# A change to a kernel

A Trainium2 kernel in raw Bass. Each change is traced through the code before it is run; then its result is given, and at the end why.

## The inputs

From the reference program:

~~~python
kernel_name = 'mk_gnn_ffn_d4_gnn_r16_22e692'
~~~

The reference program's inputs, by name, type and shape:

~~~text
x: float32 [3125, 256]
src: int32 [50000]
dst: int32 [50000]
edge_attr_256: float32 [50000, 256]
L0_gnn_W: float32 [256, 8, 32]
L0_gnn_att_src: float32 [8, 32]
L0_gnn_att_dst: float32 [8, 32]
L0_gnn_bias: float32 [256]
L0_ffn_gate_w: float32 [256, 16]
L0_ffn_gate_b: float32 [16]
L0_ffn_w1: float32 [16, 256, 512]
L0_ffn_b1: float32 [16, 512]
L0_ffn_w2: float32 [16, 512, 256]
L0_ffn_b2: float32 [16, 256]
L0_ffn_gamma: float32 [256]
L0_ffn_beta: float32 [256]
L1_gnn_W: float32 [8, 256, 32]
L1_gnn_a_src: float32 [8, 32]
L1_gnn_a_dst: float32 [8, 32]
L1_ffn_Wr: float32 [256, 8]
L1_ffn_br: float32 [8]
L1_ffn_W1: float32 [8, 256, 512]
L1_ffn_b1: float32 [8, 512]
L1_ffn_W2: float32 [8, 512, 256]
L1_ffn_b2: float32 [8, 256]
L1_ffn_gamma: float32 [256]
L1_ffn_beta: float32 [256]
L2_gnn_W1: float32 [256, 8, 32]
L2_gnn_a_src1: float32 [8, 32]
L2_gnn_a_dst1: float32 [8, 32]
L2_gnn_b1: float32 [256]
L2_gnn_W2: float32 [256, 1, 256]
L2_gnn_a_src2: float32 [1, 256]
L2_gnn_a_dst2: float32 [1, 256]
L2_gnn_b2: float32 [256]
L2_ffn_W_gat: float32 [256, 16]
L2_ffn_att_src: float32 [4, 4]
L2_ffn_att_dst: float32 [4, 4]
L2_ffn_b_gat: float32 [16]
L2_ffn_ln_gamma: float32 [16]
L2_ffn_ln_beta: float32 [16]
L2_ffn_W1: float32 [4, 256, 512]
L2_ffn_b1: float32 [4, 512]
L2_ffn_W2: float32 [4, 512, 256]
L2_ffn_b2: float32 [4, 256]
L2_ffn_edge_index: int32 [2, 65536]
L3_gnn_Wq: float32 [256, 256]
L3_gnn_bq: float32 [256]
L3_gnn_Wk: float32 [256, 256]
L3_gnn_bk: float32 [256]
L3_gnn_Wv: float32 [256, 256]
L3_gnn_bv: float32 [256]
L3_gnn_We: float32 [256, 256]
L3_gnn_Ws: float32 [256, 256]
L3_gnn_bs: float32 [256]
L3_ffn_Wr: float32 [256, 8]
L3_ffn_br: float32 [8]
L3_ffn_W1: float32 [8, 256, 256]
L3_ffn_b1: float32 [8, 256]
L3_ffn_g1: float32 [8, 256]
L3_ffn_be1: float32 [8, 256]
L3_ffn_m1: float32 [8, 256]
L3_ffn_v1: float32 [8, 256]
L3_ffn_W2: float32 [8, 256, 256]
L3_ffn_b2: float32 [8, 256]
L3_ffn_g2: float32 [8, 256]
L3_ffn_be2: float32 [8, 256]
L3_ffn_m2: float32 [8, 256]
L3_ffn_v2: float32 [8, 256]
L3_ffn_Wo: float32 [8, 256, 256]
L3_ffn_bo: float32 [8, 256]
~~~

## The kernel

This version passes the check below. Parts that the changes do not touch are left out, as marked.

~~~python
import math
from contextlib import ExitStack
import numpy as np
import concourse.bass as bass
from concourse import mybir
F32 = mybir.dt.float32
BF16 = mybir.dt.bfloat16
I32 = mybir.dt.int32
U32 = mybir.dt.uint32
ALU = mybir.AluOpType
ACT = mybir.ActivationFunctionType
AX = mybir.AxisListType
P = 128
N_NODES = 3125
D = 256
DC = D // P
NT = -(-N_NODES // P)
NPAD = NT * P
LAST = N_NODES - (NT - 1) * P
N_EDGES = 50000
HEADS = 8
C = D // HEADS
ROW = D + HEADS
STEPS = (N_EDGES + NT * (P - 1)) // P + 1
BATCH = 8
SLOTS = 4
# ... lines 27 to 37 left out
NEG = -1.0e30
UN = 5
assert NT % UN == 0
CK = 16
NCK = STEPS // CK
GR = 4
MOE_E = 16
MOE_R = 4
PIECES = 3
MOE_T = (2 * NPAD + MOE_E * (P - 1)) // P
HC = C + 1
HW = HEADS * HC
RW = HW + HEADS
# ... lines 51 to 60 left out
    def sb(self, name, shape, dt=F32):
        return self.stack.enter_context(self.nc.sbuf_tensor(f"{self.name}_{name}", shape, dt))
    def psum(self, name, shape, dt=F32):
        return self.stack.enter_context(self.nc.psum_tensor(f"{self.name}_{name}", shape, dt))
    def sem(self, name):
        return self.stack.enter_context(self.nc.semaphore(f"{self.name}_{name}"))
class Chain:
    def __init__(self, eng, sem):
        self.eng, self.sem, self.n = eng, sem, 0
# ... lines 70 to 84 left out
def over_partitions(ap, n=P):
    return ap.partition_broadcast(n)
# ... lines 87 to 112 left out
def edge_schedule(nc, K, x_in, src, dst):
    G4 = 4
    KP = STEPS // G4
# ... lines 116 to 118 left out
    with Phase(nc, "sched") as ph:
# ... lines 120 to 141 left out
        part = ph.sb("part", [KP, G4, NT])
# ... lines 143 to 150 left out
        rows = ph.sb("rows", [KP, G4, 2, P])
        ids = ph.sb("ids", [KP, G4, P])
        valid = ph.sb("valid", [KP, G4, P])
        rel = ph.sb("rel", [KP, G4, P])
        rel1 = ph.sb("rel1", [KP, G4, P])
        rel_b = ph.sb("rel_b", [KP, G4, P], BF16)
# ... lines 157 to 162 left out
        cut = ph.sb("cut", [KP, G4, 2, P], BF16)
        ps_off = ph.psum("ps_off", [P, NT])
        ps_tab = ph.psum("ps_tab", [P, STEPS])
        pads, ld, made, dv, offs, rdy = (ph.sem(s) for s in ("pads", "ld", "made", "dv", "offs", "rdy"))
# ... lines 167 to 176 left out
        with nc.Block() as block:
# ... lines 178 to 235 left out
            def _(dve):
# ... lines 237 to 308 left out
                head = ends[:, 0, 0:STEPS].rearrange("h (c k) -> h c k", k=CK)
# ... lines 310 to 349 left out
def norm_and_transpose(nc, K, name, y, xn, xnT, norm=True):
# ... lines 351 to 354 left out
        stats_done, var_ready, std_ready, dv, xn_ready, turned, kept = (
            ph.sem(s) for s in ("stats_done", "var_ready", "std_ready", "dv", "xn_ready", "turned", "kept"))
# ... lines 357 to 388 left out
class TileNorm:
    def __init__(self, nc, ph, y, xn, xnT, eps, groups, depth, ident):
        self.nc, self.y, self.xn, self.xnT, self.eps, self.groups, self.ident = nc, y, xn, xnT, eps, groups, ident
# ... lines 392 to 394 left out
        self.stats_done, self.var_ready, self.std_ready, self.dv, self.xn_ready, self.turned, self.kept = (
            ph.sem("norm_" + s) for s in ("stats_done", "var_ready", "std_ready", "dv", "xn_ready", "turned", "kept"))
# ... lines 397 to 402 left out
    def rows(self, dve, g):
        ts = self.groups[g]
        at = slice(ts[0], ts[-1] + 1)
# ... lines 406 to 411 left out
    def root(self, act, g):
        at = slice(self.groups[g][0], self.groups[g][-1] + 1)
# ... lines 414 to 426 left out
class Kept:
    def __init__(self, nc, stack):
        def sb(name, shape, dt=F32):
            return stack.enter_context(nc.sbuf_tensor(name, shape, dt))
        self.x = sb("x", [P, NT, D])
        self.ident = sb("ident", [P, P])
        self.ones = sb("ones", [P, P])
        self.col = sb("col", [P, P])
        self.row = sb("row", [P, 1])
# ... lines 436 to 453 left out
        self.rel_rows = nc.dram_tensor("rel_rows", (STEPS, P), BF16, kind="Internal").ap()
def norm_project(nc, K, name, y, xn, xnT, norm, w_view, att, att_heads, h_rows, adp, own):
    with Phase(nc, name) as ph:
# ... lines 457 to 461 left out
        rest = ph.sb("rest", [P, NT, HEADS])
        nt = TileNorm(nc, ph, y, xn, xnT, 1e-5, NORM_GROUPS, AHEAD + 1, K.ident[:])
        ps = [ph.psum(f"ps{u}", [P, D + 2 * HEADS]) for u in range(UN)]
        w_in, w_ready, dv, projected, h_kept, stored, ones_set = (
            ph.sem(s) for s in ("w_in", "w_ready", "dv", "projected", "h_kept", "stored", "ones_set"))
        with nc.Block() as block:
# ... lines 468 to 487 left out
            def _(dve):
# ... lines 489 to 502 left out
                for a in range(2):
                    to = w[:, :, D + a * HEADS:D + (a + 1) * HEADS]
                    frm = red[:, a] if att_heads == HEADS else red[:, a].to_broadcast([P, DC, HEADS])
# ... lines 506 to 536 left out
            def _(act):
# ... lines 538 to 541 left out
                for t in range(NT):
# ... lines 543 to 548 left out
                    nc.scalar.copy(h[:, t, HW:RW + HEADS], ps[t % UN][:, D:D + 2 * HEADS]).then_inc(h_kept, 1)
def w_loads(w_view):
    return sum(len(w_view(c)) for c in range(DC)) + 2
class EdgeTerms:
    PER_CHUNK = 4
    WALKS = 4
    TILES = -(-N_EDGES // P)
    def __init__(self, walk, edge_attr, we, rows):
        own = self.PER_CHUNK * (NCK - 2)
        self.attr, self.we, self.rows = edge_attr, we, rows
        head = 2 if walk < self.WALKS - 1 else 1
        assert (self.WALKS - 1) * (2 + own) + own + 1 == self.TILES
        base = walk * (2 + own)
        self.first = base + (2 if head == 2 else 0)
        start = base if head == 2 else self.TILES - 1
        self.head = (start * P, min((start + head) * P, N_EDGES))
    def edges(self, c):
        start = (self.first + c * self.PER_CHUNK) * P
        return slice(start, start + self.PER_CHUNK * P)
# ... lines 568 to 604 stand in the diff
        z = ph.sb("z", [P, CK, HEADS])
        lg = ph.sb("lg", [P, 2, CK, HEADS])
        ad = ph.sb("ad", [P, CK, HEADS])
        last_max = ph.sb("last_max", [P, 2, CK, HEADS]) if loops else None
        local = ph.sb("local", [P, 2, P])
        placed = ph.sb("placed", [P, CK, 2])
        run = ph.sb("run", [HEADS, 2 * CK])
        top = ph.sb("top", [HEADS, 2, 2 * CK])
        top_c = ph.sb("top_c", [HEADS, 1])
        f = ph.sb("f", [HEADS, 1])
        f_diag = ph.sb("f_diag", [HEADS, HEADS])
        first_hot = ph.sb("first_hot", [HEADS, P])
        spread = ph.sb("spread", [HEADS, 2, CK, HEADS])
        init = ph.sb("init", [P, 2])
        fwd = ph.sb("fwd", [P, P])
        seg_max = ph.sb("seg_max", [P, P])
        x = ph.sb("x", [P, CK, HEADS])
# ... lines 622 to 650 stand in the diff
                for c in range(NCK):
                    for g in range(NG4):
# ... lines 653 to 663 stand in the diff
            @block.sync
            def _(sp):
                def head_view(buf, rows):
# ... lines 667 to 683 stand in the diff
                        sp.dma_start(to, frm).then_inc(ea_in[1], 16)
                    if c < NTERM:
                        if c >= 1:
# ... lines 687 to 767 stand in the diff
                        nc.vector.tensor_tensor(last_max[:, m], by_edge, bcast(K.last_t[:, bass.ds(c * CK, CK)], HEADS), ALU.mult)
                    nc.vector.tensor_tensor(x[:], lg[:, m], by_edge, ALU.subtract).then_inc(x_made, 1)
                def weigh(c, i, g):
                    if g == 0:
                        dve.wait_ge(p_made, c + 1)
                    dve.wait_ge(summed, c * CK + (GR * g + SUM0 - GR))
                    nc.vector.tensor_tensor(msg[:, g % 2, :, 0:HW].rearrange("p u (h c) -> p u h c", c=HC),
                                            stage[:, i % SL, g * GR:(g + 1) * GR, 0:HW].rearrange("p u (h c) -> p u h c", c=HC),
                                            bcast(ps_p[:, g * GR:(g + 1) * GR, :], HC), ALU.mult).then_inc(msg_built, 1)
                def rescale(c, blk):
                    dve.wait_ge(f_placed, c + 1)
                    dve.wait_ge(added, c * CK + GR)
                    to = acc[:, bass.ds(blk, 1), 0:HW].rearrange("p a (h c) -> p (a h) c", c=HC)
                    nc.vector.scalar_tensor_tensor(to, bcast(ps_f, HC), 1.0, to, ALU.add, ALU.mult).then_inc(scaled, 1)
                def adds(c, g, blks):
                    def add(u):
                        t = g * GR + u
                        if t == 0:
                            dve.wait_ge(scaled, c + 1)
                        dve.wait_ge(summed, c * CK + (t + 1 + SUM0))
                        dve.wait_ge(added, c * CK + (t + GR))
                        to = acc[:, bass.ds(blks[t], 1), :].rearrange("p a d -> p (a d)")
                        nc.vector.tensor_tensor(to, to, ps_sum[u][:], ALU.add).then_inc(added, 1)
                    return add
                def chunk(c, j, i, after):
                    weigh(c, i, 0)
# ... lines 794 to 813 stand in the diff
                nc.vector.memset(acc[:], 0.0).then_inc(cleared, 1)
                dve.wait_ge(cleared, 2)
# ... lines 816 to 830 stand in the diff
                    if not (isinstance(c, int) and c == 0):
                        act.wait_ge(summed, c * CK + (GR * g + GR + SUM0 - CK))
                    for u in range(GR):
                        t = c * CK + (g * GR + u)
                        ins = nc.scalar.activation(hot[:, g, u, :], K.col[:], ACT.Abs, bias=K.nrel_t[:, bass.ds(t, 1)])
                    ins.then_inc(hot_near, 1)
                    act.wait_ge(hot_near, c * NG4 + g + 1)
                    nc.scalar.activation(hot[:, g], hot[:, g], ACT.Relu, bias=K.ones[:, 0:1], scale=-1.0).then_inc(hot_built, 1)
                def last_maxima(c, m, g):
                    if loops:
                        act.wait_ge(summed, c * CK + (GR * g + SUM0 - GR))
                        nc.scalar.copy(msg[:, g % 2, :, HW:MW], last_max[:, m, g * GR:(g + 1) * GR, :]).then_inc(w_placed, 1)
                def rescaling(c, m):
                    act.wait_ge(topc_made, c + 1)
                    nc.scalar.activation(f[:], top_c[:], ACT.Exp, bias=top[:, 1 - m, 2 * CK - 1:2 * CK], scale=-1.0).then_inc(f_made, 1)
                def weights(c):
                    act.wait_ge(x_made, c + 1)
                    nc.scalar.activation(ps_p[:], x[:], ACT.Exp).then_inc(p_made, 1)
                def keep_turned(c, h):
                    act.wait_ge(ea_turned, 2 * c + (2 + h))
# ... lines 851 to 876 stand in the diff
                    ins = nc.scalar.copy(eaT[:, u, :, 0:n], ps_e[:].rearrange("p (u c e) -> p u c e", u=2, c=DC)[:, u, :, 0:n])
                ins.then_inc(eaT_kept, 1)
                act.wait_ge(e_made, 1)
                for u, n in enumerate(head_tiles):
                    ins = nc.scalar.copy(e_s[0:n, 1, u, :], ps_e[0:n, u * D:(u + 1) * D])
                ins.then_inc(e_kept, 1)
                rescaling(0, 0)
                edges_hot(0, 0)
# ... lines 885 to 891 left out
            def _(pe):
                def turn_attr(c, m, h, loaded, tiles=(P, P)):
                    if h == 0:
                        pe.wait_ge(ea_in[m], loaded)
                    if not (isinstance(c, int) and c < 0):
                        pe.wait_ge(e_kept, 2 * c + (1 + h))
# ... lines 898 to 907 left out
                def expand(c, m, blks):
                    pe.wait_ge(hotT_built, c + 1)
                    if not (isinstance(c, int) and c == 0):
                        pe.wait_ge(lg_made, c)
                    for u in range(CK):
                        last = nc.tensor.matmul(ps_ad[:, u].rearrange("p j h -> p (j h)"), hotT[:, u * P:(u + 1) * P],
                                                adp[:, bass.ds(blks[u], 1)].rearrange("p a j h -> p (a j h)"), start=True, stop=True)
# ... lines 915 to 921 stand in the diff
                def place_tops(c):
                    pe.wait_ge(tops_spread, c + 1)
                    for n in range(2):
                        last = nc.tensor.matmul(ps_init[:, n:n + 1], spread[:, n].rearrange("h k i -> h (k i)"), K.ones[0:HEADS, 0:1], start=True, stop=True)
                    last.then_inc(inits_made, 1)
                def turn_maxima(c):
                    pe.wait_ge(maxed, c + 1)
                    nc.tensor.transpose(maxT, seg_max[:], K.ident[:]).then_inc(max_turned, 1)
                def place_f(c):
                    pe.wait_ge(diag_made, c + 1)
                    nc.tensor.matmul(ps_f, first_hot[:], f_diag[:], start=True, stop=True).then_inc(f_placed, 1)
                def scatter(c, g, first=0, end=GR):
                    if first == 0:
                        pe.wait_ge(hot_built, c * NG4 + g + 1)
                        if loops:
                            pe.wait_ge(w_placed, c * NG4 + g + 1)
                        pe.wait_ge(msg_built, c * NG4 + g + 1)
                    for u in range(first, end):
                        pe.wait_ge(added, c * CK + (g * GR + u + 1))
# ... lines 941 to 970 stand in the diff
                pe.wait_ge(eaT_kept, 1)
                for u, n in enumerate(head_tiles):
                    for k in range(DC):
                        last = nc.tensor.matmul(ps_e[0:n, u * D:(u + 1) * D], eaT[:, u, k, 0:n], we[:, k, :], start=(k == 0), stop=(k == DC - 1))
# ... lines 975 to 988 stand in the diff
    _, ids = nc.values_load_multi_w_load_instructions(K.blk_row[0:1, bass.ds(c * CK, CK)], engines=(engine,), min_val=0, max_val=NT,
                                                            skip_runtime_bounds_check_because="edge_schedule counts the blocks that a step is past: 0 to NT whatever the edges are")
    return ids
def segment_softmax(nc, K, name, L):
    with Phase(nc, name) as ph:
        lt = ph.sb("lt", [P, RUNE])
        ft = ph.sb("ft", [P, RUNE])
# ... lines 996 to 1004 left out
        init = ph.sb("init", [P, 2])
# ... lines 1006 to 1008 left out
        ps_init = ph.psum("ps_init", [P, 2])
        packed, keyin, seg_made, seg_t, segw = (ph.sem(s) for s in ("packed", "keyin", "seg_made", "seg_t", "segw"))
        turned, lt_kept, dv, col_ready, row_ready, carry_ready, init_ready, maxed, turned2, L_less, ex = (
            ph.sem(s) for s in ("turned", "lt_kept", "dv", "col_ready", "row_ready", "carry_ready", "init_ready", "maxed", "turned2", "L_less", "ex"))
        groups = [range(g, min(g + PAIR, RUN)) for g in range(0, RUN, PAIR)]
        by_run = L[:].rearrange("p (k g) h -> p g k h", g=RUN)
        with nc.Block() as block:
            @block.sync
            def _(sp):
                for kk in range(KK):
                    sp.dma_start(keys[kk * HEADS:(kk + 1) * HEADS, :],
                                 over_partitions(K.keys_d[0, kk * RUNE:kk * RUNE + RUNE + 2], HEADS)).then_inc(keyin, 16)
            @block.tensor
            def _(pe):
# ... lines 1023 to 1030 left out
                for a in range(2):
                    if a:
                        pe.wait_ge(segw, 1)
                    nc.tensor.transpose(ps_seg[0:1, :], seg[:, a:a + 1], K.ident[:]).then_inc(seg_t, 1)
# ... lines 1035 to 1060 left out
            def _(dve):
# ... lines 1062 to 1078 left out
                for d in range(2):
                    frm, to, mask = (lt, ft, mask_f) if d == 0 else (ft, lt, mask_r)
# ... lines 1081 to 1102 left out
def aggregate_values(nc, K, name, L, accs, edge_rows):
# ... lines 1104 to 1109 left out
    with Phase(nc, name) as ph:
        stage = ph.sb("stage", [P, SLOTS, BATCH, D])
# ... lines 1112 to 1115 left out
        near, hot_built, weighed, far_weighed, w_placed, summed, zeroed, added = (
            ph.sem(s) for s in ("near", "hot_built", "weighed", "far_weighed", "w_placed", "summed", "zeroed", "added"))
        gathered = [ph.sem(f"gathered{m}") for m in range(SLOTS)]
        with nc.Block() as block:
# ... lines 1120 to 1127 left out
            def _(dve):
                nc.vector.memset(accs[0], 0.0).then_inc(zeroed, 1)
                def weigh(n):
                    dve.wait_ge(gathered[n % SLOTS], 16 * (n // SLOTS + 1))
                    if n >= 2:
                        dve.wait_ge(summed, (n - 2) * BATCH + NEAR)
                    weighted(nc.vector, msg, stage, n, near_part).then_inc(weighed, 1)
                def add(n, ids):
                    for u in range(BATCH):
                        q = n * BATCH + u
                        dve.wait_ge(summed, q + 1)
                        if q == 0:
                            dve.wait_ge(zeroed, 2)
                        if q >= 2:
                            dve.wait_ge(added, q - 1)
                        to = accs[u % 2][:, bass.ds(ids[n % 2 * BATCH + u], 1), :].rearrange("p a d -> p (a d)")
                        nc.vector.tensor_tensor(to, to, ps[u][:], ALU.add).then_inc(added, 1)
# ... lines 1145 to 1193 left out
        dv, inv_made, far = (ph.sem(s) for s in ("dv", "inv_made", "far"))
# ... lines 1195 to 1215 left out
def finish_gat(nc, K, name, acc, eps, bias, out, relu=False, add=True, own_rows=None, own=None):
# ... lines 1217 to 1224 left out
        dv, bias_in, own_in, to_exp, exp_made, inv_made, far = (
            ph.sem(s) for s in ("dv", "bias_in", "own_in", "to_exp", "exp_made", "inv_made", "far"))
# ... lines 1227 to 1301 left out
class Heads:
    def __init__(self, nc, ph, name, loops):
        self.rows = nc.dram_tensor(f"{name}_h_rows", (NPAD, RW), F32, kind="Internal").ap()
        self.adp = ph.sb(f"adp_{name}", [P, NT + 1, PIECES, HEADS], BF16)
        self.own = ph.sb(f"own_{name}", [P, NT, HEADS]) if loops else None
def gat_nodes(nc, K, name, heads, w_view, att, att_heads, src_x, norm=True):
# ... lines 1308 to 1311 left out
def gat_layer(nc, K, name, w_view, att, att_heads, eps, bias, part, relu=False, unused=None):
# ... lines 1313 to 1332 left out
GN = GT * P
HALF = GN // 2
NG = NT // GT
# ... lines 1336 to 1383 left out
        dv, gap_ready, exp_ready = ph.sem("dv"), ph.sem("gap_ready"), ph.sem("exp_ready")
# ... lines 1385 to 1412 left out
        dv, less, ex = ph.sem("dv"), ph.sem("less"), ph.sem("ex")
# ... lines 1414 to 1427 left out
def global_gates(nc, K, name, xnT, wr, br, capacity, gates, picked_w, picked):
    E = 8
    with Phase(nc, name) as ph:
# ... lines 1431 to 1438 left out
        row = ph.sb("row", [1, E + 2])
        ps = ph.psum("ps", [P, 64])
        w_in, dv, feat_ready, made, to_exp, ex, row_ready, spread = (
            ph.sem(n) for n in ("w_in", "dv", "feat_ready", "made", "to_exp", "ex", "row_ready", "spread"))
        with nc.Block() as block:
# ... lines 1444 to 1493 left out
            def _(act):
                for n in range(3):
                    act.wait_ge(to_exp, n + 1)
                    part = r[1][:] if n < 2 else r[1][:, 0:1]
                    nc.scalar.activation(part, part, ACT.Exp).then_inc(ex, 1)
class GatedRows:
    def __init__(self, nc, ph, gates, E, rows, acc, summed):
        self.nc, self.gates, self.E, self.rows, self.acc, self.summed = nc, gates, E, rows, acc, summed
# ... lines 1502 to 1505 left out
    def add(self, dve, r, tile, e):
        dve.wait_ge(self.summed, r + 2)
        row = self.b[:, bass.ds(e, 1), :].rearrange("p a d -> p (a d)")
        self.nc.vector.scalar_tensor_tensor(self.acc[:, tile, :], row, self.gates[:, tile, bass.ds(e, 1)], self.acc[:, tile, :],
                                            ALU.mult, ALU.add).then_inc(self.laid, 1)
        dve.wait_ge(self.laid, r + 1)
# ... lines 1512 to 1537 left out
def experts(nc, K, name, xnT, acc, gates, E, w1, b1, w2, func, F, picked=None, af=None, b2=None):
# ... lines 1539 to 1543 left out
    PER = 2 * NG
# ... lines 1545 to 1552 left out
        claimed, h_made, h_kept, y_done, added, pads_set = (ph.sem(n) for n in ("claimed", "h_made", "h_kept", "y_done", "added", "pads_set"))
# ... lines 1554 to 1669 left out
        at = ph.sb("at", [P, NT, E])
# ... lines 1671 to 1684 left out
        dv, gap_ready, exp_ready, both_made, counted = (ph.sem(s) for s in ("dv", "gap_ready", "exp_ready", "both_made", "counted"))
# ... lines 1686 to 1759 left out
        sent = [ph.sem(f"sent{g}") for g in range(NT // UN)]
        b_in, turned, kept, made, added = (ph.sem(n) for n in ("b_in", "turned", "kept", "made", "added"))
# ... lines 1762 to 1946 left out
        added = ph.sem("added")
# ... lines 1948 to 2002 left out
        var_ready, std_ready, dv, scaled, rows_made, far, placed, summed = (
            ph.sem(s) for s in ("var_ready", "std_ready", "dv", "scaled", "rows_made", "far", "placed", "summed"))
# ... lines 2005 to 2058 left out
        w_in, made, kept, added = (ph.sem(s) for s in ("w_in", "made", "kept", "added"))
        stored = [ph.sem(f"stored{m}") for m in range(2)]
# ... lines 2061 to 2114 left out
def edge_values(nc, K, name, kv_rows, val_rows, q, L, scale):
    EB = 4
    ES = 2
    UB = 4
# ... lines 2119 to 2122 left out
        rel_b = ph.sb("rel_b", [P, UB, EB * P], BF16)
# ... lines 2124 to 2128 left out
        nrow_made, hot_near, hot_built, q_made, kj_made, v_made, prod_made, red_made, lg_made = (
            ph.sem(s) for s in ("nrow_made", "hot_near", "hot_built", "q_made", "kj_made", "v_made", "prod_made", "red_made", "lg_made"))
        kv_in = [ph.sem(f"kv_in{m}") for m in range(UB)]
        e_in = [ph.sem(f"e_in{m}") for m in range(UB)]
        rel_in = [ph.sem(f"rel_in{m}") for m in range(UB)]
        stored = [ph.sem(f"stored{m}") for m in range(ES)]
# ... lines 2135 to 2158 left out
                def store(n):
                    sp.wait_ge(v_made, n + 1)
                    sp.dma_start(val_rows[n * EB:(n + 1) * EB].rearrange("s p d -> p s d"), vj[:, n % ES]).then_inc(stored[n % ES], 16)
# ... lines 2162 to 2195 left out
                def logits(n):
                    dve.wait_ge(red_made, n + 1)
                    nc.vector.scalar_tensor_tensor(L[:, n * EB:(n + 1) * EB, :], red[:, n % ES], scale, bcast(K.bad_t[:, n * EB:(n + 1) * EB], HEADS),
                                                   ALU.mult, ALU.add).then_inc(lg_made, 1)
# ... lines 2200 to 2224 left out
    PER = 2 * NG
# ... lines 2226 to 2243 left out
        v_in, v_turned, dv, var_ready, std_ready, vec_ready, claimed, h_made, h_kept, y_done, added, pair_set, pads_set, out_stored = (
            ph.sem(n) for n in ("v_in", "v_turned", "dv", "var_ready", "std_ready", "vec_ready", "claimed", "h_made", "h_kept", "y_done", "added", "pair_set",
                                "pads_set", "out_stored"))
# ... lines 2247 to 2370 left out
GH, GE = 4, 4
GV = GH * GE + GH
GTILES = G_EDGES // P
GB = 8
# ... lines 2375 to 2380 left out
        top = keep.sb("top", [P, GH])
# ... lines 2382 to 2390 left out
        top = ph.sb("top", [P, GH])
# ... lines 2392 to 2399 left out
        w_in, w_ready, dv, made, top_ready, turned, diag_ready, spread, nb_ready, stored = (
            ph.sem(s) for s in ("w_in", "w_ready", "dv", "made", "top_ready", "turned", "diag_ready", "spread", "nb_ready", "stored"))
# ... lines 2402 to 2460 left out
def gate_edges(nc, K, name, edge_index, nb, top, src_rows, agg):
# ... lines 2462 to 2464 left out
    HALF = GB // 2
# ... lines 2466 to 2476 left out
        ad = ph.sb("ad", [P, GH, NT])
        lo_b = ph.sb("lo_b", [P, LB, GB * P], BF16)
        hotT = ph.sb("hotT", [P, 3, GB * P])
# ... lines 2480 to 2486 left out
        wide = ph.sb("wide", [P, 2, GB, NT, GV])
# ... lines 2488 to 2492 left out
        e_in, dv, tables, lo_made, lo_turned, loT_made, lo_sent, ad_made, weighed, z_made, p_made, wide_made, summed, loops, total, zm = (
            ph.sem(s) for s in ("e_in", "dv", "tables", "lo_made", "lo_turned", "loT_made", "lo_sent", "ad_made", "weighed", "z_made", "p_made",
                                "wide_made", "summed", "loops", "total", "zm"))
# ... lines 2496 to 2568 left out
                def weigh(n):
                    s = n % 2
                    dve.wait_ge(p_made, n + 1)
                    nc.vector.tensor_tensor(val[s][:, :, 0:W].rearrange("p u (h e) -> p u h e", h=GH),
                                            srow[:, n % 4, :, 0:W].rearrange("p u (h e) -> p u h e", h=GH), bcast(val[s][:, :, W:GV], GE), ALU.mult).then_inc(weighed, 1)
                    dve.wait_ge(weighed, n + 1)
                    dve.wait_ge(summed, 1 + GB * max(n - 1, 0))
                    for u in range(GB):
                        nc.vector.tensor_tensor(wide[:, s, u], bcast(hot_hi[:, n % 3, u, :], GV), val[s][:, u, :].unsqueeze(1).to_broadcast([P, NT, GV]), ALU.mult).then_inc(wide_made, 1)
# ... lines 2578 to 2629 left out
                def expand(n):
                    pe.wait_ge(hotT_made, n + 1)
                    if n >= 2:
                        pe.wait_ge(taken, 2 * (n - 1))
                    for u in range(GB):
                        last = nc.tensor.matmul(ps_d[2 * (n % 2) + u // HALF][:, u % HALF].rearrange("p h t -> p (h t)"), hotT[:, n % 3, u * P:(u + 1) * P],
                                                ad[:].rearrange("p h t -> p (h t)"), start=True, stop=True)
                    last.then_inc(expanded, 1)
# ... lines 2638 to 2658 left out
        lg = ph.sb("lg", [P, NT, 8])
        v_in, dv, var_ready, std_ready = (ph.sem(s) for s in ("v_in", "dv", "var_ready", "std_ready"))
# ... lines 2661 to 2703 left out
        K = Kept(nc, stack)
# ... lines 2705 to 2785 left out
~~~

## The check

Each version is built for the chip and then run in the instruction-level simulator with its race detector on. The run must end, and the outputs must be finite and agree with the reference within bounds. A version can fail by a data race, a semaphore race, a deadlock, NaN or inf, wrong values, a read of memory that it has not written, or a refusal by the build. The simulator fills memory that was never written with NaN and refuses most reads of bytes that still belong to an earlier tile.

## Change 1, to the kernel above

~~~diff
--- before.py
+++ after.py
@@ -568,37 +568,39 @@
 class ZeroRows:
     PIECES = 16
     WIDE = MOE_T * D // PIECES
+    REP, RESTS = 4, 4
     def __init__(self, nc, ph, unused_rows, rest_rows):
         self.nc = nc
-        self.zeros = ph.sb("zeros", [P, self.WIDE])
+        self.zeros = ph.sb("zeros", [P, self.WIDE // self.REP])
         self.set, self.sent = ph.sem("zeros_set"), ph.sem("zeros_sent")
         self.unused = unused_rows.rearrange("r d -> (r d)").rearrange("(n p q) -> n p q", n=self.PIECES, p=P)
-        self.rest = rest_rows.rearrange("r d -> (r d)")
-        self.whole, self.over = divmod(self.rest.shape[0] // P, self.WIDE)
-        self.count = self.PIECES + self.whole + 1
-        assert 0 < self.over
+        per = rest_rows.shape[0] * rest_rows.shape[1] // P
+        parts = next(n for n in range(per // self.zeros.shape[1], per + 1) if per % (self.RESTS * n) == 0 and per // n <= self.zeros.shape[1])
+        self.wide, self.reps = per // parts, parts // self.RESTS
+        self.rest = rest_rows.rearrange("r d -> (r d)").rearrange("(n p q) -> n p q", n=self.RESTS, p=P)
+        self.count = self.PIECES + self.RESTS
     def clear(self, dve):
         self.nc.vector.memset(self.zeros[:], 0.0).then_inc(self.set, 1)
     def send(self, sp, n):
         if n == 0:
             sp.wait_ge(self.set, 1)
         if n < self.PIECES:
-            sp.dma_start(self.unused[n], self.zeros[:]).then_inc(self.sent, 16)
+            sp.dma_start(self.unused[n].rearrange("p (a q) -> p a q", a=self.REP), self.zeros[:].unsqueeze(1).to_broadcast([P, self.REP, self.WIDE // self.REP])).then_inc(self.sent, 16)
         elif n < self.count:
-            at = (n - self.PIECES) * P * self.WIDE
-            wide = self.WIDE if n < self.count - 1 else self.over
-            sp.dma_start(self.rest[at:at + P * wide].rearrange("(p q) -> p q", p=P), self.zeros[:, 0:wide]).then_inc(self.sent, 16)
+            frm = self.zeros[:, 0:self.wide].unsqueeze(1).to_broadcast([P, self.reps, self.wide])
+            sp.dma_start(self.rest[n - self.PIECES].rearrange("p (a q) -> p a q", a=self.reps), frm).then_inc(self.sent, 16)
     def settle(self, sp):
         sp.wait_ge(self.sent, 16 * self.count)
 def gat_edges(nc, K, name, h_rows, adp, acc, loops, part, unused=None):
     MW = HW + (HEADS if loops else 0)
     NG4 = CK // GR
     SUM0 = 16
-    SL, PER = 3, 6
-    assert (NCK - 2) % PER == 0 and PER % SL == 0 and PER % 2 == 0
+    SL, PER = 4, 4
+    REST = 2
+    assert (NCK - REST) % PER == 0 and PER % SL == 0 and PER % 2 == 0
     with Phase(nc, name) as ph:
         stage = ph.sb("stage", [P, SL, CK, RW])
-        rel_b = ph.sb("rel_b", [P, 2, CK * P], BF16)
+        rel_b = ph.sb("rel_b", [P, CK * P], BF16)
         hotT = ph.sb("hotT", [P, CK * P], BF16)
         hot = ph.sb("hot", [P, NG4, GR, P])
         msg = ph.sb("msg", [P, 2, GR, MW])
@@ -622,29 +624,31 @@
         ps_sum = [ph.psum(f"ps_sum{u}", [P, MW]) for u in range(GR)]
         ps_ad = ph.psum("ps_ad", [P, CK, PIECES, HEADS])
         ps_p = ph.psum("ps_p", [P, CK, HEADS])
-        ps_w = ph.psum("ps_w", [P, 2 * P + 2 * CK + 2 + HEADS])
+        ps_w = ph.psum("ps_w", [P, 3 * P + 2 * CK + 2 + HEADS])
         ps_e = ph.psum("ps_e", [P, 2 * D])
         we = ph.sb("we", [P, DC, D])
         ea = ph.sb("ea", [P, 2, EdgeTerms.PER_CHUNK, D])
         eaT = ph.sb("eaT", [P, 2, DC, P])
-        e_s = ph.sb("e_s", [P, 2, EdgeTerms.PER_CHUNK, D])
+        e_s = ph.sb("e_s", [P, 2, EdgeTerms.PER_CHUNK // 2, D])
         head_rows = part.head[1] - part.head[0]
         head_tiles = [P] * (head_rows // P) + ([head_rows % P] if head_rows % P else [])
         NTERM = NCK - 2
         we_in, ea_turned, eaT_kept, e_made, e_kept = (ph.sem(s) for s in ("we_in", "ea_turned", "eaT_kept", "e_made", "e_kept"))
         ea_in = [ph.sem(f"ea_in{m}") for m in range(2)]
         e_stored = [ph.sem(f"e_stored{m}") for m in range(2)]
-        lgT, maxT, ps_ends = ps_w[:, 0:P], ps_w[:, P:2 * P], ps_w[0:HEADS, 2 * P:2 * P + 2 * CK]
-        ps_init, ps_f = ps_w[:, 2 * P + 2 * CK:2 * P + 2 * CK + 2], ps_w[:, 2 * P + 2 * CK + 2:]
+        lgT, maxT, ps_ends = (ps_w[:, 0:P], ps_w[:, P:2 * P]), ps_w[:, 2 * P:3 * P], ps_w[0:HEADS, 3 * P:3 * P + 2 * CK]
+        ps_init, ps_f = ps_w[:, 3 * P + 2 * CK:3 * P + 2 * CK + 2], ps_w[:, 3 * P + 2 * CK + 2:]
         zr = None if unused is None else ZeroRows(nc, ph, unused, K.e_rows[N_EDGES:STEPS * P, :])
         assert zr is None or zr.count <= NCK
-        rel_in = [ph.sem(f"rel_in{m}") for m in range(2)]
+        rel_in = ph.sem("rel_in")
         gathered = [ph.sem(f"gathered{m}") for m in range(SL)]
         (cleared, hotT_built, expanded, lg_made, lg_turned, ends_made, ends_placed, topc_made, tops_spread, f_made, diag_made, f_placed,
-         inits_made, maxed, max_turned, x_made, p_made, scaled, hot_near, hot_built, msg_built, w_placed, summed, added, dv) = (
+         inits_made, maxed, max_turned, x_made, p_made, scaled, hot_near, hot_built, msg_built, w_placed, summed, added,
+         lg_steps, end_steps, top_steps, max_steps) = (
             ph.sem(s) for s in ("cleared", "hotT_built", "expanded", "lg_made", "lg_turned", "ends_made", "ends_placed", "topc_made", "tops_spread",
                                 "f_made", "diag_made", "f_placed", "inits_made", "maxed", "max_turned", "x_made", "p_made", "scaled",
-                                "hot_near", "hot_built", "msg_built", "w_placed", "summed", "added", "dv"))
+                                "hot_near", "hot_built", "msg_built", "w_placed", "summed", "added",
+                                "lg_steps", "end_steps", "top_steps", "max_steps"))
         with nc.Block() as block:
             @block.gpsimd
             def _(pool):
@@ -653,11 +657,11 @@
                         if c >= SL:
                             pool.wait_ge(msg_built, NG4 * (c - SL) + g + 1)
                             if g == 1:
-                                pool.wait_ge(lg_turned, c - SL + 2)
+                                pool.wait_ge(lg_turned, c - SL + 3)
                             elif g == 2:
-                                pool.wait_ge(ends_placed, c - SL + 2)
+                                pool.wait_ge(inits_made, c - SL + 2)
                             elif g == 3:
-                                pool.wait_ge(inits_made, c - SL + 2)
+                                pool.wait_ge(ends_placed, c - SL + 3)
                         for u in range(g * GR, (g + 1) * GR):
                             nc.gpsimd.indirect_dma_start(out=stage[:, c % SL, u, :], out_offset=None, in_=h_rows,
                                                          in_offset=bass.IndirectOffsetOnAxis(ap=K.src_t[:, c * CK + u:c * CK + u + 1], axis=0)).then_inc(gathered[c % SL], 16)
@@ -667,17 +671,22 @@
                     if len(head_tiles) > 1:
                         return buf[:, 1, 0:len(head_tiles), :], rows.rearrange("(u p) d -> p u d", p=P)
                     return buf[0:head_tiles[0], 1, 0, :], rows
-                def store(c):
-                    sp.wait_ge(e_kept, 2 * c + 3)
+                def store(c, h):
+                    sp.wait_ge(e_kept, 2 * c + (2 + h))
                     if c < 0:
                         frm, to = head_view(e_s, part.rows[part.head[0]:part.head[1], :])
                     else:
-                        frm, to = e_s[:, c % 2], part.rows[part.edges(c), :].rearrange("(u p) d -> p u d", p=P)
-                    sp.dma_start(to, frm).then_inc(e_stored[c % 2], 16)
+                        frm, to = e_s[:, h], part.rows[part.edges(c), :].rearrange("(u p) d -> p u d", p=P)[:, 2 * h:2 * h + 2, :]
+                    sp.dma_start(to, frm).then_inc(e_stored[h], 16)
+                def rel(c):
+                    if c >= 1:
+                        sp.wait_ge(hotT_built, c)
+                    sp.dma_start(rel_b[:], over_partitions(K.rel_rows[c * CK:(c + 1) * CK, :].rearrange("s e -> (s e)"))).then_inc(rel_in, 16)
+                rel(0)
+                rel(1)
                 for c in range(NCK):
-                    if c >= 2:
-                        sp.wait_ge(hotT_built, c - 1)
-                    sp.dma_start(rel_b[:, c % 2, :], over_partitions(K.rel_rows[c * CK:(c + 1) * CK, :].rearrange("s e -> (s e)"))).then_inc(rel_in[c % 2], 16)
+                    if c + 2 < NCK:
+                        rel(c + 2)
                     if c == 0:
                         sp.dma_start(we[:], part.we.rearrange("(c p) f -> p c f", p=P)).then_inc(we_in, 16)
                         to, frm = head_view(ea, part.attr[part.head[0]:part.head[1], :])
@@ -687,81 +696,75 @@
                             sp.wait_ge(ea_turned, 2 * c - 1)
                         sp.dma_start(ea[:, c % 2], part.attr[part.edges(c), :].rearrange("(u p) d -> p u d", p=P)).then_inc(ea_in[c % 2], 16)
                     if 1 <= c < 2:
-                        store(-1)
-                    if 3 <= c < NTERM + 3:
-                        store(c - 3)
+                        store(-1, 1)
+                    if c >= 2:
+                        store(c - 2, 0)
+                        store(c - 2, 1)
                     if zr is not None:
                         zr.send(sp, c)
-                for c in range(NCK - 3, NTERM):
-                    store(c)
                 for m in range(2):
-                    sp.wait_ge(e_stored[m], 16 * (NTERM // 2 + 1))
+                    sp.wait_ge(e_stored[m], 16 * (NTERM + 1))
                 if zr is not None:
                     zr.settle(sp)
             @block.vector
             def _(dve):
-                SEG2 = 2
-                STEP = SEG2 + 2 + 2 + 2
                 def nodes_hot(c, j, i):
-                    m = i % 2
-                    dve.wait_ge(rel_in[m], j * (PER // 2 * 16) + (i // 2 * 16 + 16))
+                    dve.wait_ge(rel_in, j * (PER * 16) + (i * 16 + 16))
                     if not (isinstance(c, int) and c == 0):
                         dve.wait_ge(expanded, c)
-                    nc.vector.tensor_scalar(hotT[:], rel_b[:, m, :], K.row[:], None, ALU.is_equal).then_inc(hotT_built, 1)
+                    nc.vector.tensor_scalar(hotT[:], rel_b[:], K.row[:], None, ALU.is_equal).then_inc(hotT_built, 1)
                 def logits(c, j, i):
                     m = i % 2
                     dve.wait_ge(expanded, c + 1)
-                    nc.vector.tensor_reduce(ad[:], ps_ad[:].rearrange("p k j h -> p k h j"), AX.X, ALU.add).then_inc(dv, 1)
+                    nc.vector.tensor_reduce(ad[:], ps_ad[:].rearrange("p k j h -> p k h j"), AX.X, ALU.add).then_inc(lg_steps, 1)
                     dve.wait_ge(gathered[i % SL], j * (PER // SL * 16 * CK) + (i // SL * 16 * CK + 16 * CK))
-                    dve.wait_ge(dv, c * STEP + 1)
-                    nc.vector.tensor_tensor(z[:], stage[:, i % SL, :, HW:RW], ad[:], ALU.add).then_inc(dv, 1)
-                    dve.wait_ge(dv, c * STEP + 2)
+                    dve.wait_ge(lg_steps, c * 2 + 1)
+                    nc.vector.tensor_tensor(z[:], stage[:, i % SL, :, HW:RW], ad[:], ALU.add).then_inc(lg_steps, 1)
+                    dve.wait_ge(lg_steps, c * 2 + 2)
                     nc.vector.scalar_tensor_tensor(lg[:, m], z[:], 0.2, z[:], ALU.mult, ALU.max).then_inc(lg_made, 1)
                 def tile_ends(c, i, add):
                     cut_f, cut_r = (K.cuts[:, bass.ds(c, 1), a, :].rearrange("p c e -> p (c e)") for a in range(2))
                     dve.wait_ge(lg_turned, c + 1)
-                    nc.vector.tensor_tensor_scan(local[:, 1, :], cut_f, lgT, NEG, ALU.add, ALU.max).then_inc(dv, 1)
+                    if not (isinstance(c, int) and c == 0):
+                        dve.wait_ge(inits_made, c)
+                    nc.vector.tensor_tensor_scan(local[:, 1, :], cut_f, lgT[i % 2], NEG, ALU.add, ALU.max).then_inc(end_steps, 1)
                     add(0)
-                    nc.vector.tensor_tensor_scan(local[:, 0, :][:, ::-1], cut_r, lgT[:, ::-1], NEG, ALU.add, ALU.max).then_inc(dv, 1)
+                    nc.vector.tensor_tensor_scan(local[:, 0, :][:, ::-1], cut_r, lgT[i % 2][:, ::-1], NEG, ALU.add, ALU.max).then_inc(end_steps, 1)
                     add(1)
-                    dve.wait_ge(dv, c * STEP + SEG2 + 2)
+                    dve.wait_ge(end_steps, c * 2 + 2)
                     cols = local[:].rearrange("p a e -> p (a e)")[:, 0:2 * P:2 * P - 1]
                     nc.vector.tensor_tensor(placed[:], cols.unsqueeze(1).to_broadcast([P, CK, 2]), bcast(K.of_tile[:], 2), ALU.mult).then_inc(ends_made, 1)
                     add(2)
                     add(3)
-                def tile_tops(c, i, add):
+                def tile_tops(c, i):
                     m = i % 2
                     link_f, link_r = (link[:, bass.ds(c, 1), :].rearrange("p c e -> p (c e)") for link in (K.links_f, K.links_r))
                     before = top[:, 1 - m, 2 * CK - 1:2 * CK]
                     dve.wait_ge(ends_placed, c + 1)
-                    nc.vector.tensor_tensor_scan(run[:], link_f, ps_ends, before, ALU.add, ALU.max).then_inc(dv, 1)
-                    dve.wait_ge(dv, c * STEP + SEG2 + 3)
-                    nc.vector.tensor_tensor_scan(top[:, m, :][:, ::-1], link_r, run[:][:, ::-1], NEG, ALU.add, ALU.max).then_inc(dv, 1)
-                    add(0)
-                    dve.wait_ge(dv, c * STEP + SEG2 + 4)
+                    nc.vector.tensor_tensor_scan(run[:], link_f, ps_ends, before, ALU.add, ALU.max).then_inc(top_steps, 1)
+                    dve.wait_ge(top_steps, c * 2 + 1)
+                    nc.vector.tensor_tensor_scan(top[:, m, :][:, ::-1], link_r, run[:][:, ::-1], NEG, ALU.add, ALU.max).then_inc(top_steps, 1)
+                    dve.wait_ge(top_steps, c * 2 + 2)
                     nc.vector.scalar_tensor_tensor(top_c[:], top[:, m, 0:1], link_f[:, 0:1], before, ALU.add, ALU.max).then_inc(topc_made, 1)
                     by_end = top[:, m, :].rearrange("h (k j) -> h j k", j=2)
                     nc.vector.tensor_tensor(spread[:], bcast(by_end, HEADS), K.head_of[:].unsqueeze(1).to_broadcast([HEADS, 2, CK, HEADS]),
                                             ALU.mult).then_inc(tops_spread, 1)
-                    for u in range(1, GR):
-                        add(u)
-                def edge_maxima(c, i, add):
+                def edge_maxima(c, i):
                     cut_f, cut_r = (K.cuts[:, bass.ds(c, 1), a, :].rearrange("p c e -> p (c e)") for a in range(2))
                     nc.vector.tensor_scalar(first_hot[:], K.col[0:HEADS, :], K.first_rel[:, bass.ds(c, 1)], None, ALU.is_equal)
                     dve.wait_ge(inits_made, c + 1)
-                    nc.vector.tensor_copy(init[:], ps_init).then_inc(dv, 1)
-                    add(0)
-                    dve.wait_ge(dv, c * STEP + SEG2 + 5)
-                    nc.vector.tensor_tensor_scan(fwd[:], cut_f, lgT, init[:, 0:1], ALU.add, ALU.max).then_inc(dv, 1)
-                    add(1)
+                    nc.vector.tensor_copy(init[:], ps_init).then_inc(max_steps, 1)
+                    dve.wait_ge(max_steps, c * 2 + 1)
+                    nc.vector.tensor_tensor_scan(fwd[:], cut_f, lgT[i % 2], init[:, 0:1], ALU.add, ALU.max).then_inc(max_steps, 1)
                     dve.wait_ge(f_made, c + 1)
                     nc.vector.scalar_tensor_tensor(f_diag[:], K.ident[0:HEADS, 0:HEADS], f[:], K.ident[0:HEADS, 0:HEADS], ALU.mult, ALU.subtract).then_inc(diag_made, 1)
-                    dve.wait_ge(dv, c * STEP + SEG2 + 6)
+                    dve.wait_ge(max_steps, c * 2 + 2)
                     nc.vector.tensor_tensor_scan(seg_max[:][:, ::-1], cut_r, fwd[:][:, ::-1], init[:, 1:2], ALU.add, ALU.max).then_inc(maxed, 1)
-                    add(2)
-                    add(3)
-                def exponents(c, i):
+                def exponents(c, i, with_ends):
                     m = i % 2
+                    dve.wait_ge(f_placed, c + 1)
+                    if with_ends:
+                        dve.wait_ge(ends_placed, c + 2)
                     dve.wait_ge(max_turned, c + 1)
                     by_edge = maxT.rearrange("p (k h) -> p k h", h=HEADS)
                     if loops:
@@ -794,20 +797,29 @@
                     blks = block_ids(nc, mybir.EngineType.DVE, K, c)
                     rescale(c, blks[0])
                     if after >= 1:
-                        logits(c + 1, j, i + 1)
-                    for g, step in enumerate((tile_ends, tile_tops, edge_maxima)):
-                        weigh(c, i, g + 1)
-                        if after >= 1:
-                            step(c + 1, i + 1, adds(c, g, blks))
-                        else:
-                            for u in range(GR):
-                                adds(c, g, blks)(u)
+                        tile_tops(c + 1, i + 1)
+                    if after >= 2:
+                        logits(c + 2, j, i + 2)
+                    weigh(c, i, 1)
+                    if after >= 3:
+                        nodes_hot(c + 3, j, i + 3)
+                    for u in range(GR):
+                        adds(c, 0, blks)(u)
+                    weigh(c, i, 2)
+                    if after >= 2:
+                        tile_ends(c + 2, i + 2, adds(c, 1, blks))
+                    else:
+                        for u in range(GR):
+                            adds(c, 1, blks)(u)
                     if after >= 1:
-                        exponents(c + 1, i + 1)
-                    if after >= 2:
-                        nodes_hot(c + 2, j, i + 2)
+                        edge_maxima(c + 1, i + 1)
+                    weigh(c, i, 3)
                     for u in range(GR):
-                        adds(c, GR - 1, blks)(u)
+                        adds(c, 2, blks)(u)
+                    if after >= 1:
+                        exponents(c + 1, i + 1, after >= 2)
+                    for u in range(GR):
+                        adds(c, 3, blks)(u)
                 if zr is not None:
                     zr.clear(dve)
                 nc.vector.memset(top[:], NEG).then_inc(cleared, 1)
@@ -816,15 +828,21 @@
                 dve.sem_inc(added, GR)
                 nodes_hot(0, 0, 0)
                 logits(0, 0, 0)
-                for step in (tile_ends, tile_tops, edge_maxima):
-                    step(0, 0, lambda u: None)
                 nodes_hot(1, 0, 1)
-                exponents(0, 0)
-                with dve.Fori(0, (NCK - 2) // PER) as j:
+                tile_ends(0, 0, lambda u: None)
+                tile_tops(0, 0)
+                logits(1, 0, 1)
+                nodes_hot(2, 0, 2)
+                tile_ends(1, 1, lambda u: None)
+                edge_maxima(0, 0)
+                exponents(0, 0, True)
+                with dve.Fori(0, (NCK - REST) // PER - 1) as j:
                     for i in range(PER):
-                        chunk(j * PER + i, j, i, 2)
-                chunk(NCK - 2, (NCK - 2) // PER, 0, 1)
-                chunk(NCK - 1, (NCK - 2) // PER, 1, 0)
+                        chunk(j * PER + i, j, i, 3)
+                LAST = (NCK - REST) // PER - 1
+                for i in range(PER + REST):
+                    c = LAST * PER + i
+                    chunk(c, LAST, i, min(3, NCK - 1 - c))
             @block.scalar
             def _(act):
                 def edges_hot(c, g):
@@ -851,26 +869,26 @@
                     nc.scalar.copy(eaT[:].rearrange("p u c e -> p (u c e)"), ps_e[:]).then_inc(eaT_kept, 1)
                 def keep_terms(c, m, h, stored):
                     act.wait_ge(e_made, 2 * c + (2 + h))
-                    if h == 0:
-                        act.wait_ge(e_stored[m], stored)
-                    nc.scalar.copy(e_s[:, m, 2 * h:2 * h + 2, :], ps_e[:].rearrange("p (u d) -> p u d", d=D)).then_inc(e_kept, 1)
+                    act.wait_ge(e_stored[h], stored)
+                    nc.scalar.copy(e_s[:, h], ps_e[:].rearrange("p (u d) -> p u d", d=D)).then_inc(e_kept, 1)
                 def chunk(c, m, after, j=None):
                     last_maxima(c, m, 0)
+                    if after:
+                        rescaling(c + 1, 1 - m)
                     for g in range(1, NG4):
                         if j is not None and g == 3:
                             keep_turned(c, 0)
                         edges_hot(c, g)
                         last_maxima(c, m, g)
                     if j is not None:
-                        keep_terms(c, m, 0, j * 16 + 16)
+                        keep_terms(c, m, 0, j * 32 + (16 * m + 16))
                     if after:
-                        rescaling(c + 1, 1 - m)
                         edges_hot(c + 1, 0)
                         if j is not None:
                             keep_turned(c, 1)
                         weights(c + 1)
                     if j is not None:
-                        keep_terms(c, m, 1, None)
+                        keep_terms(c, m, 1, j * 32 + (16 * m + 16))
                 act.sem_inc(e_stored[0], 16)
                 act.wait_ge(ea_turned, 1)
                 for u, n in enumerate(head_tiles):
@@ -915,7 +933,7 @@
                     last.then_inc(expanded, 1)
                 def turn_logits(c, m):
                     pe.wait_ge(lg_made, c + 1)
-                    nc.tensor.transpose(lgT, lg[:, m].rearrange("p k h -> p (k h)"), K.ident[:]).then_inc(lg_turned, 1)
+                    nc.tensor.transpose(lgT[m], lg[:, m].rearrange("p k h -> p (k h)"), K.ident[:]).then_inc(lg_turned, 1)
                 def place_ends(c):
                     pe.wait_ge(ends_made, c + 1)
                     nc.tensor.matmul(ps_ends, K.of_head[:], placed[:].rearrange("p k j -> p (k j)"), start=True, stop=True).then_inc(ends_placed, 1)
@@ -941,30 +959,28 @@
                         nc.tensor.matmul(ps_sum[u][:], hot[:, g, u, :], msg[:, g % 2, u, :], start=True, stop=True).then_inc(summed, 1)
                 def chunk(c, m, after, j=None):
                     scatter(c, 0)
+                    if after >= 2:
+                        turn_logits(c + 2, m)
                     if after >= 1:
-                        turn_logits(c + 1, 1 - m)
+                        place_tops(c + 1)
                     if after >= 2:
                         turn_attr(c, m, 0, j * 16 + 16 * (m + 1))
                     scatter(c, 1)
-                    if after >= 1:
-                        place_ends(c + 1)
+                    if after >= 3:
+                        expand(c + 3, m, block_ids(nc, mybir.EngineType.PE, K, c + 3))
                     if after >= 2:
                         attr_terms(c, 0)
                     scatter(c, 2)
-                    if after >= 1:
-                        place_tops(c + 1)
                     if after >= 2:
                         turn_attr(c, m, 1, None)
-                    scatter(c, 3, 0, GR // 2)
                     if after >= 1:
+                        turn_maxima(c + 1)
                         place_f(c + 1)
-                        turn_maxima(c + 1)
-                    scatter(c, 3, GR // 2)
                     if after >= 2:
-                        blks = block_ids(nc, mybir.EngineType.PE, K, c + 2)
+                        place_ends(c + 2)
+                    scatter(c, 3)
                     if after >= 2:
                         attr_terms(c, 1)
-                        expand(c + 2, m, blks)
                 pe.sem_inc(summed, SUM0)
                 pe.wait_ge(we_in, 16)
                 turn_attr(-1, 1, 0, 16, head_tiles)
@@ -975,14 +991,20 @@
                 last.then_inc(e_made, 1)
                 expand(0, 0, block_ids(nc, mybir.EngineType.PE, K, 0))
                 turn_logits(0, 0)
+                expand(1, 1, block_ids(nc, mybir.EngineType.PE, K, 1))
                 place_ends(0)
+                turn_logits(1, 1)
                 place_tops(0)
+                expand(2, 0, block_ids(nc, mybir.EngineType.PE, K, 2))
+                turn_maxima(0)
                 place_f(0)
-                turn_maxima(0)
-                expand(1, 1, block_ids(nc, mybir.EngineType.PE, K, 1))
-                with pe.Fori(0, NCK // 2 - 1) as j:
+                place_ends(1)
+                with pe.Fori(0, NCK // 2 - 2) as j:
                     for m in range(2):
-                        chunk(j * 2 + m, m, 2, j)
+                        chunk(j * 2 + m, m, 3, j)
+                LAST = NCK // 2 - 2
+                chunk(NCK - 4, 0, 3, LAST)
+                chunk(NCK - 3, 1, 2, LAST)
                 chunk(NCK - 2, 0, 1)
                 chunk(NCK - 1, 1, 0)
 def block_ids(nc, engine, K, c):
~~~

### Trace

1. The diff, hunk by hunk.
 - `ZeroRows`: `zeros` shrinks to `WIDE // REP` columns, sources become broadcasts, `rest` is cut into 4 DMAs.
 - `gat_edges` head: `SL, PER = 4, 4`, `REST = 2`, `rel_b` goes from two slots to one.
 - Buffers: `ps_w` gains a third P-wide part, `lgT` becomes a pair, `e_s` halves, `rel_in` becomes one semaphore, and `dv` splits into four step semaphores.
 - gpsimd: waits on `lg_turned`, `inits_made` and `ends_placed` shift.
 - sync: `store(c, h)`, `rel(c)`, two `rel` calls before the loop, and `rel(c + 2)` at the head of each trip.
 - vector: step functions and chunk order change, with logits two chunks ahead and `nodes_hot` three.
 - scalar: `keep_terms` waits on `e_stored[h]`, and `rescaling` moves earlier.
 - tensor: new chunk order, a new prologue, and peeled last chunks.

2. Constants. STEPS = (50000 + 25·127)//128 + 1 = 416, NCK = 26, NTERM = 24. The assert gives 24 % 4 = 0. The vector loop makes 5 trips of 4 (chunks 0 to 19), then LAST = 5 gives chunks 20 to 25. The tensor loop makes 11 trips of 2 (0 to 21), then 22, 23, 24, 25. The `after` values agree on both: 3 up to chunk 22, then 2, 1, 0.

3. Do the zero rows still cover everything? MOE_T = 65, WIDE = 1040, and `zeros` holds 260 columns; 4·260 = 1040. For the rest, 3248 rows·256/128 = 6496. The first n from 24 with 6496 % (4n) = 0 and quotient at most 260 is 28, so `wide` = 232 and `reps` = 7; 7·232 = 1624 = 6496/4. `count` = 20, at most 26. Only the source repeats elements, which the Trainium skill's DMA page allows. Coverage is exact.

4. PSUM size. `ps_w` is 3·128 + 32 + 2 + 8 = 426 fp32, 1704 bytes, under the 2 KiB bank. Banks: four `ps_sum`, then `ps_ad`, `ps_p`, `ps_w`, `ps_e`, eight in all. In SBUF, `stage` grows by 16·272·4 = 17408 bytes, offset by 4096 from `rel_b`, 4096 from `e_s`, and 3120 where `zeros` exists. The total depends on omitted lines and cannot be formed.

5. Can the tensor engine write `ps_w` while the vector engine reads it? Different columns of one bank still collide, by the Trainium skill's PSUM page. In middle chunk c, vector reads `ps_f` and `ps_ends`, then `logits(c+2)` raises `lg_made` to c+3. `turn_logits(c+2)` waits for that value, and `place_tops(c+1)` follows it. `tile_ends(c+2)` waits `lg_turned` c+3 and, by the new line `dve.wait_ge(inits_made, c)`, `inits_made` c+2. `turn_maxima(c+1)` waits `maxed` c+2, issued after vector's reads of `lgT` and `ps_init`. `exponents(c+1, ..., True)` waits `f_placed` c+2, `ends_placed` c+3 and `max_turned` c+2 before reading `maxT`. These semaphore lines keep the bank's uses apart.

6. Is one `rel_b` slot safe? `rel(c)` waits `hotT_built` c for c ≥ 1, so chunk c-1's row has been consumed before the overwrite. `nodes_hot(c)` waits `rel_in` at 16(c+1); at j = 0, i = 2 that is 48. Only one rel DMA is therefore in flight per count. The data ordering closes, but the sync queue now blocks on vector progress much earlier, so the prologue needs a hand run.

7. Sync queue at the start, in order:
 - `rel(0)`: no wait.
 - `rel(1)`: waits `hotT_built` ≥ 1.
 - trip c = 0: `if c + 2 < NCK: rel(c + 2)`, that is `rel(2)`, which begins with `sp.wait_ge(hotT_built, 2)`.
 - only after that, under `if c == 0`: `sp.dma_start(we[:], ...).then_inc(we_in, 16)` and the head attribute load.

 In the old order, the c = 0 trip sent its rel row without a wait and then loaded `we` at once.

8. Vector queue at the start. After the clears, `nodes_hot(0, 0, 0)` waits `rel_in` ≥ 16, met by `rel(0)`, and raises `hotT_built` to 1. That releases `rel(1)`, so `rel_in` reaches 32. Next, `logits(0, 0, 0)` begins with `dve.wait_ge(expanded, 1)`. `nodes_hot(1, 0, 1)` comes after it and itself waits `expanded` ≥ 1. So `hotT_built` cannot reach 2 until `expand(0)` has completed.

9. Tensor queue at the start: `pe.sem_inc(summed, SUM0)`, then `pe.wait_ge(we_in, 16)`, then `turn_attr(-1, 1, 0, 16, head_tiles)`, then the head matmuls behind `pe.wait_ge(eaT_kept, 1)`, and only then `expand(0, 0, ...)`, whose last matmul raises `expanded` to 1. Question: is there another source for any of these counts? The only increment of `we_in` printed is the `we` DMA. The only increment of `expanded` is in `expand`. The only increment of `hotT_built` is in `nodes_hot`. The pre-increments shown (`added`, `summed`, `e_stored[0]`) touch none of them. The few omitted lines in this block close the scalar section and finish `turn_attr`, which itself sits behind the `we_in` wait.

10. The cycle. Sync, at `hotT_built` ≥ 2, has not issued the `we` load. Tensor, at `we_in` ≥ 16 with the value 0, has not issued `expand(0)`. Vector, at `expanded` ≥ 1, has not issued `nodes_hot(1)`. Scalar sits at `act.wait_ge(ea_turned, 1)`, which tensor raises only past the same wait. Gpsimd may gather its first four chunks and then waits `msg_built`. A DMA behind a sequencer wait on its own queue cannot be issued, since the skill's DMA page places semaphore waits on the issuing sequencer. No timing breaks the ring.

11. Remaining places, briefly. `e_stored[h]` totals 25 stores each, so the final wait is 16·25, matching `NTERM + 1`; half 0 gets its missing head store from `act.sem_inc(e_stored[0], 16)`. `store(c - 2, 1)` at c = 2 waits `e_kept` 3. Gpsimd's `lg_turned, c - SL + 3` needs 3 at c = 4, issued in tensor chunk 0. None of this code is reached.

12. Weighing. The bank sharing and zero-row arithmetic hold up. The prologue ring of steps 7 to 10 is met on every schedule, before chunk 0 finishes. The forecast is that the engines stop waiting on one another, with the `we` load stuck behind `rel(2)`.

Verdict before the run: it deadlocks (chance of passing: 3 in 100).

### Result

The version deadlocked.

~~~text
DeadlockException: Deadlock detected!
simulate(): machine quiescent with 18 timeline(s) still parked — deadlock:
  core 0 I-1077: parked on SemWait { wait: SyncWait { sync_type: semaphore, id: 175, ant_name: Some("l0_edges_msg_built"), wait_mode: sem_ge_imm, wait_value: Some(1), wait_reg: None }, receive_overhead_ns: 8 }
  core 0 I-2291: parked on SemWait { wait: SyncWait { sync_type: semaphore, id: 156, ant_name: Some("l0_edges_hotT_built"), wait_mode: sem_ge_imm, wait_value: Some(2), wait_reg: None }, receive_overhead_ns: 0 }
  core 0 I-2519: parked on SemWait { wait: SyncWait { sync_type: semaphore, id: 157, ant_name: Some("l0_edges_expanded"), wait_mode: sem_ge_imm, wait_value: Some(1), wait_reg: None }, receive_overhead_ns: 7 }
  core 0 I-5208: parked on SemWait { wait: SyncWait { sync_type: semaphore, id: 140, ant_name: Some("l0_edges_ea_turned"), wait_mode: sem_ge_imm, wait_value: Some(1), wait_reg: None }, receive_overhead_ns: 8 }
[cut]
~~~

## Trying a fix

Step 10 found this ring. The message shows `hotT_built` at 2 (sync, I-2291), `expanded` at 1 (vector, I-2519) and `ea_turned` at 1 (scalar, I-5208); it is cut before `we_in`. The repair issues the `we` and head loads before `rel(2)`.

~~~diff
--- before.py
+++ after.py
@@ -686,10 +686,10 @@
                 rel(1)
                 for c in range(NCK):
-                    if c + 2 < NCK:
-                        rel(c + 2)
                     if c == 0:
                         sp.dma_start(we[:], part.we.rearrange("(c p) f -> p c f", p=P)).then_inc(we_in, 16)
                         to, frm = head_view(ea, part.attr[part.head[0]:part.head[1], :])
                         sp.dma_start(to, frm).then_inc(ea_in[1], 16)
+                    if c + 2 < NCK:
+                        rel(c + 2)
                     if c < NTERM:
                         if c >= 1:
~~~

Both loads now follow only `rel(1)`, whose wait needs just `nodes_hot(0)`. The tensor queue can reach `expand(0)`, and `hotT_built` reaches 2. Later trips keep their order; `rel(c + 3)` in trip c + 1 waits only on work of earlier chunks. No count or buffer changes. The remaining risk is a race or wait in the reordered chunks, which this deadlock hid; counts for `e_stored`, `rel_in` and the shared `ps_w` bank close by hand. Chance of passing: 85 in 100.

The patched version passed the check.

The run confirms that the order rel, loads, `rel(2)` lets the kernel end with values in bounds and no race reported; the patched version was not run on a chip. It cures the fault. `rel(2)` now stands behind the two loads, which have no wait of their own, and everything else in the change stays. No hunk was tested alone, so the shifted gpsimd waits, for one, are not proven needed.

## Why change 1 failed

The order of the printed lines decides it: a queue takes its waits and DMAs in order, so a load behind a wait is not issued until that wait is met, and here it can never be met. The Trainium skill's DMA page adds that semaphore waits happen on the issuing sequencer before dispatch, so a chip would hang too (not run).

In the passing kernel the rel wait applied only from c = 2, after the c = 0 trip had issued both loads.

The trace in hindsight. The forecast was right, and steps 7 to 10 decided it.

Step 11 is false in "None of this code is reached": `act.sem_inc(e_stored[0], 16)` precedes `act.wait_ge(ea_turned, 1)` on the scalar queue, so it executes before the hang.

Step 9 rested on left-out lines when it said the omitted ones "finish `turn_attr`"; `attr_terms`, called later, is not printed either. Step 3's 6496 assumes `K.e_rows` is 256 wide, which is not printed.

The deadlock itself settled nothing about the `ps_w` bank or the zero rows; the patched version, which keeps those lines, passed the check. The SBUF total that step 4 left open did fit, because the message comes from `simulate()`, which runs only after the build.

To carry over. When a change adds a wait to a queue or moves one ahead of other work, list what that queue still has to issue behind the wait and follow the awaited increment back through the other engines' queues to see whether it needs any of that work.
